# Two attention blocks with feed-forward and layer norms over paired sequences

A Trainium2 kernel in raw Bass, and a series of changes to it. Each change is traced through the code, then its result is given.

The kernel takes sixteen pairs of sequences through a causal self-attention `A`, a cross-attention with feed-forward layer `Bc`, and a second attention block `C` with an added side input. `PLAN` is one list of steps, and `run` lets each engine emit the steps it owns in that order, so each engine has its own program-ordered stream. PE writes products and transposes into the PSUM banks `J`, `E` and `X`; ScalarE and VectorE read them, and Pool works on SBUF buffers such as `S` and `P`. Block `C` works in `own[0]` up to `SPLIT` and then alternates with `own[1]`, which reuses buffers of `A`. Counting semaphores, raised by one step per pair or half and awaited with values computed from `n`, order the engines.

## The inputs

The reference program's inputs, by name, type and shape:

~~~text
x: float32 [32, 64, 128]
ctx_1024: float32 [32, 64, 128]
fside_Bx16xSxS2_0: float32 [32, 16, 64, 64]
L0_xattn_Wq1: float32 [16, 128, 8]
L0_xattn_Wk1: float32 [16, 128, 8]
L0_xattn_Wv1: float32 [16, 128, 8]
L0_xattn_Wq2: float32 [16, 128, 8]
L0_xattn_Wk2: float32 [16, 128, 8]
L0_xattn_Wv2: float32 [16, 128, 8]
L0_xattn_ln1_g: float32 [128]
L0_xattn_ln1_b: float32 [128]
L0_xattn_ln2_g: float32 [128]
L0_xattn_ln2_b: float32 [128]
L0_xattn_ln3_g: float32 [128]
L0_xattn_ln3_b: float32 [128]
L0_xattn_fc1_w: float32 [128, 128]
L0_xattn_fc1_b: float32 [128]
L0_xattn_fc2_w: float32 [128, 128]
L0_xattn_fc2_b: float32 [128]
L1_xattn_wq: float32 [128, 1024]
L1_xattn_bq: float32 [1024]
L1_xattn_wk: float32 [128, 1024]
L1_xattn_bk: float32 [1024]
L1_xattn_wv: float32 [128, 1024]
L1_xattn_bv: float32 [1024]
L1_xattn_wo: float32 [1024, 128]
L1_xattn_bo: float32 [128]
L1_xattn_ln_g: float32 [128]
L1_xattn_ln_b: float32 [128]
~~~

## The kernel

This version passes the check below. Parts that the changes do not touch are left out, as marked.

~~~python
from contextlib import ExitStack
import numpy as np
import concourse.bass as bass
from concourse import mybir
F32 = mybir.dt.float32
BF16 = mybir.dt.bfloat16
F32R = mybir.dt.float32r
ALU = mybir.AluOpType
ACT = mybir.ActivationFunctionType
AX = mybir.AxisListType
P = 128
B, S, D, H = 32, 64, 128, 16
PAIRS = B // 2
DK0 = D // H
DK1 = 64
HD = H * DK1
J = H // 2
HALF = H * S // 2
QSCALE = 0.5 * float(DK1) ** -0.5
EPS0, EPS1 = 1e-5, 1e-6
BIG = -1e30
SLOT = 16
FIRST = 4
RING = 6
SPLIT = 12
WARM = 6
COOL = 6
CONST = dict(ident=P, hmask=H, rmask=H // 2, bsel=2, trow=1, own=2, power=1, eps0=1, eps1=1)
def by_half(fs):
    f = fs.reshape(PAIRS, 2, J, 2, S, S)
    halves = [np.stack([f[:, b, :, c ^ b] for b in range(2)], axis=2) for c in range(2)]
    return np.stack(halves, axis=1).transpose(0, 1, 4, 2, 3, 5).reshape(B * S, H * S)
def constants():
    p = np.arange(P)
    c = {
        "ident": np.eye(P),
        "hmask": p[:, None] // DK0 == np.arange(H)[None],
        "rmask": (p[:, None] % S) // DK0 == np.arange(H // 2)[None],
        "bsel": p[:, None] // S == np.arange(2)[None],
        "trow": p[:, None] % S,
        "own": np.where(p[:, None] // S == np.arange(2)[None], p[:, None] % S, 2 * S),
        "power": np.full((P, 1), -0.5),
        "eps0": np.full((P, 1), EPS0),
        "eps1": np.full((P, 1), EPS1),
    }
    return np.concatenate([c[k].astype(np.float32) for k in CONST], axis=1)
def bass_two_blocks(nc, consts, columns, x, xT, ctxn, ctxT, fs, Wq1, Wk1, Wv1, Wq2, Wk2, Wv2, fc1T, fc2T,
                    vecs, fc1b, wq, wk, wv, wo, bq, bk, bv, out):
    with ExitStack() as stack:
        def sb(name, shape, dt=F32):
            return stack.enter_context(nc.sbuf_tensor(name, shape, dt))
        def ps(name, banks=1):
            return stack.enter_context(nc.psum_tensor(name, [P, banks * HALF], F32))
        def sem(name):
            return stack.enter_context(nc.semaphore(name))
# ... lines 56 to 65 left out
        W = {}
# ... lines 67 to 70 left out
        VEC = ("ln1_g", "ln1_b", "ln2_g", "ln2_b", "ln3_g", "ln3_b", "ln_g", "ln_b", "bo", "fc2_b")
        vec_sb = sb("vec_sb", [P, len(VEC), D])
        vec = {n: vec_sb[:, k, :] for k, n in enumerate(VEC)}
        fc1b_sb = sb("fc1b_sb", [P, 1])
        bq_sb, bk_sb, bv_sb = (sb(n, [P, J]) for n in ("bq_sb", "bk_sb", "bv_sb"))
        bq8 = sb("bq8", [P, J])
        obias = sb("obias", [P, D])
        xTs, cTs = sb("xTs", [P, PAIRS * P]), sb("cTs", [P, PAIRS * P])
        xs, cs = sb("xs", [P, PAIRS, D]), sb("cs", [P, PAIRS, D])
        am0, m0s = sb("am0", [P, PAIRS]), sb("m0s", [P, PAIRS])
        w_self, w_columns, w_vecs, w_block0, w_ffn, w_keys, w_values, w_queries, w_out = (
            sem(n) for n in ("w_self", "w_columns", "w_vecs", "w_block0", "w_ffn", "w_keys", "w_values", "w_queries", "w_out"))
        s_xT, s_xs, s_cs, s_cT = ([sem(f"{n}_{k}") for k in range(2)] for n in ("s_xT", "s_xs", "s_cs", "s_cT"))
        s_m0, ready, bvo_ready, bq_ready, blank_ready, warmed = (
            sem(n) for n in ("s_m0", "ready", "bvo_ready", "bq_ready", "blank_ready", "warmed"))
        class Chain:
            pass
        def attention(name):
            a = Chain()
            a.J, a.EE = ps(name + "_J"), ps(name + "_E", 2)
            a.E, a.X = a.EE[:, 0:HALF], a.EE[:, HALF:2 * HALF]
            a.qk = sb(name + "_qk", [P, 2, P])
            a.kblk = sb(name + "_kblk", [P, H // 2, P])
            a.q0 = sb(name + "_q0", [P, 2, H])
            a.nz = sb(name + "_nz", [P, P], BF16)
            a.off = sb(name + "_off", [P, 2, S], mybir.dt.uint8)
            a.mx = sb(name + "_mx", [P, H])
# ... lines 98 to 147 left out
        am1, m1 = sb("am1", [P, 1]), [sb(f"m1_{k}", [P, 1]) for k in range(2)]
        x2T, hT, ffn = sb("x2T", [P, P]), sb("hT", [P, P]), Bc.J[:, 3 * P:4 * P]
        s_am, s_cm, s_xt, s_xts = (sem(n) for n in ("s_am", "s_cm", "s_xt", "s_xts"))
        s_f1, s_f1s, s_f2, s_f2s, s_f3, s_ffn = (sem(n) for n in ("s_f1", "s_f1s", "s_f2", "s_f2s", "s_f3", "s_ffn"))
        C = Chain()
        C.EE = ps("C_E", 2)
        f = [sb(f"f{k}", [P, H * S]) for k in range(2)]
        cT_hi, cT_lo = ([sb(f"{n}{k}", [P, FIRST * P], F32R) for k in range(2)] for n in ("cT_hi", "cT_lo"))
        wk_hi, wk_lo, wv_hi, wv_lo = (sb(n, [P, HD], F32R) for n in ("wk_hi", "wk_lo", "wv_hi", "wv_lo"))
        kT = [sb(f"kT{k}", [P, J, FIRST * P]) for k in range(2)]
        V = [sb(f"C_V{k}", [P, HD]) for k in range(FIRST)]
        x3r = sb("x3r", [P, D])
        own = [Chain(), Chain()]
        for k, o in enumerate(own):
            o.EE = (C.EE, A.EE)[k]
            o.E = [o.EE[:, b * HALF:(b + 1) * HALF] for b in range(2)]
            o.S = A.S if k else sb("Sc", [P, H * S])
            o.P = A.S if k else sb("Pc", [P, H * S])
            o.PT = A.PT if k else sb("PTc", [P, H * S])
            o.qT = A.kblk if k else sb("qT", [P, J, P])
            o.zT = (wk_sb if k else sb("C_zT", [P, HD]))[:].rearrange("p (j b c) -> p j b c", b=2, c=S)
            o.x3T = sb(f"x3T{k}", [P, P])
            o.mx, o.den, o.rd = (sb(f"C_{nm}{k}", [P, H]) for nm in ("mx", "den", "rd"))
        def place(n):
            return own[n % 2 if n >= SPLIT else 0]
        def before(n):
            if n <= SPLIT:
                return n - 1
            return n - 2 if n > SPLIT + 1 else -1
        def key_bank(n, g):
            return (A.E, A.X)[g] if n >= 2 * FIRST else own[0].E[g]
        def value_bank(n, m):
            return (Bc.E, Bc.X)[m] if n >= FIRST else own[0].E[m]
        C.s_fl = [sem(f"C_fl{k}") for k in range(2)]
        C.s_k = sem("C_k")
        C.s_chi, C.s_clo, C.s_whi, C.s_wlo = (sem("C_" + n) for n in ("chi", "clo", "whi", "wlo"))
        C.s_ks = sem("C_ks")
        C.s_v = sem("C_v")
        C.s_vs = sem("C_vs")
        C.s_x3t = sem("C_x3t")
        C.s_x3ts = sem("C_x3ts")
# ... lines 189 to 205 left out
        def heads(ap):
            return ap.rearrange("p (h t) -> p h t", t=S)
        def run(steps):
            for chain, step, n in PLAN:
                fn = steps.get(chain + "." + step)
                if fn:
                    fn(n)
        def cols(t, n):
            return t[:, n * P:(n + 1) * P]
        block = stack.enter_context(nc.Block())
        @block.sync
        def _(sp):
# ... lines 218 to 234 left out
            sp.dma_start(cst[:], consts).then_inc(w_self, 16)
            sp.dma_start(iota[:], columns.to_broadcast([P, S])).then_inc(w_columns, 16)
            sp.dma_start(wk_sb[:], wk).then_inc(w_keys, 16)
            load_cT(0, 0, FIRST)
            for t, ap in ((bk_sb, bk), (bq_sb, bq)):
                sp.dma_start(t[:], ap).then_inc(w_keys, 16)
            load_xT(0, 0, FIRST)
            sp.dma_start(wv_sb[:], wv).then_inc(w_values, 16)
            load_xs(0, 0, FIRST)
            sp.dma_start(vec_sb[:], vecs.rearrange("(o v) d -> o v d", o=1).to_broadcast([P, len(VEC), D])
# ... lines 245 to 249 left out
            for t, ap in ((W["fc1T"], fc1T), (W["fc2T"], fc2T), (fc1b_sb, fc1b)):
                sp.dma_start(t[:], ap).then_inc(w_ffn, 16)
            sp.dma_start(wo_sb[:], wo.rearrange("(j p) d -> p j d", p=P)).then_inc(w_out, 16)
            sp.dma_start(bv_sb[:], bv).then_inc(w_out, 16)
            sp.dma_start(wq_sb[:], wq).then_inc(w_queries, 16)
            load_xT(1, FIRST, PAIRS)
# ... lines 256 to 259 left out
            def next_f(n):
                if n + 2 < PAIRS:
                    load_f(n + 2)
            def store(n):
                sp.wait_ge(L4.s_out, n + 1)
                sp.dma_start(out[n * P:(n + 1) * P, :], osb[n % 2][:]).then_inc(s_st[n % 2], 16)
            run({"C.loadf": next_f, "C.store": store})
            for k in range(2):
                sp.wait_ge(s_st[k], 16 * PAIRS // 2)
        @block.tensor
        def _(pe):
            mm, tr = nc.tensor.matmul, nc.tensor.transpose
            def idle_products(to, count):
                for _ in range(count):
                    last = mm(to, blank[:, 0:P], blank[:], start=True, stop=True)
                return last
            def warm_first(n):
                if n >= WARM:
                    return
                idle_products(Bc.X[:, :], 2).then_inc(warmed, 1)
            def warm_last(n):
                if n >= COOL:
                    return
                pe.wait_ge(L2.s_xh, PAIRS)
                idle_products(Bc.X[:, :], 3)
            def bvo(n):
                if n:
                    return
                pe.wait_ge(w_out, 16 * 2)
                pe.wait_ge(C.s_vs, 2 * FIRST)
                for j in range(J):
                    last = mm(own[0].E[0][:, 0:D], bv_sb[:, j:j + 1].to_broadcast([P, P]), wo_sb[:, j],
                              start=(j == 0), stop=(j == J - 1))
                last.then_inc(bvo_ready, 1)
            def qkv(a, wqk):
                def step(n):
                    if a is A:
                        if n in (1, FIRST):
                            pe.wait_ge(s_xT[n // FIRST], 16)
                        if n:
                            pe.wait_ge(A.s_v, n)
                            pe.wait_ge(A.s_cut, 2 * n)
                        xq = xkv = cols(xTs, n)
                    else:
                        pe.wait_ge(s_xts, n + 1)
                        if n == 0:
                            pe.wait_ge(w_block0, 16 * 3)
                        xq, xkv = xc[:, 0], xc[:, 1]
                    mm(a.J[:, 0:P], wqk[0][:], xq, start=True, stop=True)
                    mm(a.J[:, P:2 * P], wqk[1][:], xkv, start=True, stop=True).then_inc(a.s_qkv, 1)
                return step
            def e0(a, wv1):
                def step(n):
                    pe.wait_ge(a.s_q0, n + 1)
                    xkv = cols(xTs, n) if a is A else xc[:, 1]
                    for b in range(2):
                        for r in range(2):
                            mm(a.J[S * r:S * r + S, 2 * P + S * b:2 * P + S * b + S], xkv[:, S * b:S * b + S],
                               wv1[:, S * r:S * r + S], start=True, stop=True)
                    for b in range(2):
                        last = mm(a.J[S * b:S * b + S, 0:H], a.qk[:, 1, S * b:S * b + S], a.q0[:, b], start=True,
                                  stop=True)
                    last.then_inc(a.s_e0, 1)
                return step
            def cnt(a):
                def step(n):
                    pe.wait_ge(a.s_nz, n + 1)
                    if n == 0:
                        pe.wait_ge(ready, 2)
                    for b in range(2):
                        mm(a.J[:, H + H * b:2 * H + H * b], ofb[:, b:b + 1].to_broadcast([P, P]), a.nz[:, 0:P:DK0],
                           start=True, stop=True)
                    mm(a.J[:, 3 * H:3 * H + 2], a.nz[:], ofb[:], start=True, stop=True).then_inc(a.s_cnt, 1)
                return step
            def energy(a, l, causal):
                def step(n):
                    pe.wait_ge(a.s_kblk, n + 1)
                    if a is Bc and n == 0:
                        pe.wait_ge(warmed, WARM)
                    if n:
                        pe.wait_ge(l.s_xh, n)
                    if a is A and n >= 2 * FIRST:
                        pe.wait_ge(C.s_ks, 2 * n + 2)
# ... lines 343 to 350 left out
                    if causal:
                        for hf, bank in enumerate((a.E, a.X)):
                            r = slice(S * hf, S * hf + S)
                            for b in range(2):
                                last = mm(bank[S * b:S * b + S, :], eye64[r, :],
                                          later[r, :].unsqueeze(1).to_broadcast([S, 8, S]),
                                          start=False, stop=True, skip_group_check=True)
                    last.then_inc(a.s_e, 1)
                return step
            def pt(a, hf):
                def step(n):
                    pe.wait_ge(a.s_p, 2 * n + 1 + hf)
                    bank = (a.E, a.X)[hf]
                    for j in range(4):
                        last = tr(bank[:, j * P:(j + 1) * P], a.S[:, (4 * hf + j) * P:(4 * hf + j + 1) * P], ident)
                    last.then_inc(a.s_pt, 1)
                return step
            def pv(a, hf):
                def step(n):
                    pe.wait_ge(a.s_pts, 2 * n + 1 + hf)
                    if hf == 0:
                        pe.wait_ge(a.s_v, n + 1)
                    for j in range(4 * hf, 4 * hf + 4):
                        for b in range(2):
                            q = 32 * (j % 4)
                            c = (j // 4) * P + S * b
                            last = mm(a.E[q:q + 32, c:c + S],
                                      a.V[n % 2][:, b, j].rearrange("p a c -> p (a c)"),
                                      a.PT[:, j * P + S * b:j * P + S * b + S], start=True, stop=True)
                    last.then_inc(a.s_zt, 1)
                return step
            def z(a):
                def step(n):
                    pe.wait_ge(a.s_zts, n + 1)
                    for c in range(2):
                        last = tr(a.X[:, c * P:(c + 1) * P], a.zT[:, c], ident)
                    last.then_inc(a.s_z, 1)
                return step
            def b_tr(n):
# ... lines 390 to 393 left out
                if n > 1:
                    pe.wait_ge(L3.s_xh, n - 1)
                tr(Bc.J[:, 0:P], x1[n % RING][:], ident)
                tr(Bc.J[:, P:2 * P], cm[:], ident).then_inc(s_xt, 1)
            def f1(n):
                pe.wait_ge(L2.s_out, n + 1)
                pe.wait_ge(Bc.s_v, min(n + 2, PAIRS))
                pe.wait_ge(Bc.s_cut, 2 * min(n + 2, PAIRS))
                tr(Bc.J[:, 0:P], x2[:], ident).then_inc(s_f1, 1)
            def f2(n):
                pe.wait_ge(s_f1s, n + 1)
                if n == 0:
                    pe.wait_ge(w_ffn, 16 * 3)
                mm(Bc.J[:, P:2 * P], W["fc1T"][:], x2T[:], start=True, stop=True).then_inc(s_f2, 1)
            def f3(n):
                pe.wait_ge(s_f2s, n + 1)
                mm(Bc.J[:, 2 * P:3 * P], hT[:], W["fc2T"][:], start=True, stop=True).then_inc(s_f3, 1)
            def c_k(g):
                def step(n):
# ... lines 413 to 421 left out
                    else:
                        pe.wait_ge(L1.s_xh, n)
                    hi, lo = (w[:, j * P:(j + 1) * P] for w in (wk_hi, wk_lo))
                    chi, clo = cT_hi[group % 2], cT_lo[group % 2]
                    to = key_bank(n, g)
                    mm(to, hi, chi[:], start=True, stop=False)
                    mm(to, lo, chi[:], start=False, stop=False)
                    mm(to, hi, clo[:], start=False, stop=True).then_inc(C.s_k, 1)
                return step
            def c_v(m):
                def step(n):
# ... lines 433 to 438 left out
                    else:
                        pe.wait_ge(L2.s_xh, n)
                    if n == 0:
                        pe.wait_ge(C.s_wlo, 2)
# ... lines 443 to 445 left out
                    mm(to, chi, hi, start=True, stop=False)
                    mm(to, chi, lo, start=False, stop=False)
                    mm(to, clo, hi, start=False, stop=True).then_inc(C.s_v, 1)
                return step
            def c_x3t(n):
                pe.wait_ge(L3.s_out, n + 1)
                if n == 0:
                    pe.wait_ge(C.s_vs, 2 * FIRST)
                elif n <= SPLIT:
                    pe.wait_ge(C.s_s, 2 * n)
                elif n == SPLIT + 1:
                    pe.wait_ge(L1.s_xh, PAIRS)
                else:
                    pe.wait_ge(C.s_zts, 2 * n - 2)
                tr(place(n).E[1][:, 0:P], h2[n % RING][:], ident).then_inc(C.s_x3t, 1)
            def c_q(g):
                def step(n):
                    pe.wait_ge(C.s_x3ts, n + 1)
                    if n == 0:
                        pe.wait_ge(w_queries, 16)
                        pe.wait_ge(bvo_ready, 2)
                    elif g == 0 and n > 1 and n != SPLIT + 1:
                        pe.wait_ge(L4.s_y, n - 1)
                    for j in range(4):
                        c = (4 * g + j) * P
                        last = mm(place(n).E[g][:, j * P:(j + 1) * P], wq_sb[:, c:c + P], place(n).x3T[:], start=True, stop=True)
                    last.then_inc(C.s_q, 1)
                return step
            def c_e(n):
                pe.wait_ge(C.s_qs, 2 * n + 2)
                if before(n) >= 0:
                    pe.wait_ge(C.s_zts, 2 * before(n) + 2)
                o = place(n)
                pe.wait_ge(C.s_ks, 2 * FIRST * (n // FIRST) + 2 * FIRST)
                keys = kT[n // FIRST % 2][:, :, n % FIRST * P:(n % FIRST + 1) * P]
                for j in range(J):
                    for hl in range(2):
                        r = slice(DK1 * hl, DK1 * hl + DK1)
                        for b in range(2):
                            last = mm(o.E[b][S * (hl ^ b):S * (hl ^ b) + S, j * S:(j + 1) * S], o.qT[r, j, S * b:S * b + S],
                                      keys[r, j, S * b:S * b + S], start=True, stop=True)
                last.then_inc(C.s_e, 1)
            def c_pt(g):
                def step(n):
# ... lines 490 to 496 left out
                    for j in range(4):
                        c = (4 * g + j) * P
                        last = tr(place(n).E[g][:, j * P:(j + 1) * P], place(n).P[:, c:c + P], ident)
                    last.then_inc(C.s_pt, 1)
                return step
            def c_zt(n):
# ... lines 503 to 505 left out
                for j in range(J):
                    for hl in range(2):
                        for b in range(2):
                            r, v, c = slice(S * b, S * b + S), (2 * j + hl) * DK1, j * P + S * (hl ^ b)
                            last = mm(o.E[b][DK1 * hl:DK1 * hl + DK1, j * S:(j + 1) * S], V[n % FIRST][r, v:v + DK1],
                                      o.PT[r, c:c + S], start=True, stop=True)
                last.then_inc(C.s_zt, 1)
            def c_o(n):
                pe.wait_ge(C.s_zts, 2 * n + 2)
                if n < SPLIT:
                    pe.wait_ge(C.s_s, 2 * n + 4)
                for j in range(J):
                    last = mm(place(n).E[0][:, 0:D], place(n).zT[:, j].rearrange("p b c -> p (b c)"), wo_sb[:, j],
                              start=(j == 0), stop=(j == J - 1))
                last.then_inc(C.s_o, 1)
            steps = {"K.warm": warm_first, "L.warm": warm_last, "B.tr": b_tr, "B.f1": f1, "B.f2": f2, "B.f3": f3, "C.x3t": c_x3t, "C.e": c_e, "C.zt": c_zt, "C.o": c_o, "C.bvo": bvo,
                     "A.qkv": qkv(A, [W[n] for n in ("Wq1", "Wk1")]), "A.e": energy(A, L1, True),
# ... lines 523 to 525 left out
            for nm, a in (("A", A), ("B", Bc)):
                steps |= {nm + ".e0": e0(a, W["Wv1" if a is A else "Wv2"]), nm + ".cnt": cnt(a), nm + ".pt_0": pt(a, 0), nm + ".pt_1": pt(a, 1),
                          nm + ".pv_0": pv(a, 0), nm + ".pv_1": pv(a, 1), nm + ".z": z(a)}
            pe.wait_ge(blank_ready, 1)
            idle_products(Bc.X[:, :], 7)
            pe.wait_ge(w_self, 16 * 5)
# ... lines 532 to 535 left out
                def step(n):
                    act.wait_ge(a.s_qkv, n + 1)
                    if n:
                        act.wait_ge(a.s_e, n)
                    act.copy(a.qk[:].rearrange("p a c -> p (a c)"), a.J[:, 0:2 * P]).then_inc(a.s_qk, 1)
                return step
            def exp(a, hf):
                def step(n):
                    act.wait_ge(a.s_sub, 2 * n + 1 + hf)
                    v = a.S[:, hf * HALF:(hf + 1) * HALF]
                    act.activation(v, v, ACT.Exp, scale=float(DK0) ** -0.5).then_inc(a.s_p, 1)
                return step
            def pts(a, hf):
                def step(n):
                    act.wait_ge(a.s_pt, 2 * n + 1 + hf)
                    act.copy(a.PT[:, hf * HALF:(hf + 1) * HALF], (a.E, a.X)[hf][:, :]).then_inc(a.s_pts, 1)
                return step
            def zts(a):
                def step(n):
                    act.wait_ge(a.s_zt, 2 * n + 2)
                    act.copy(a.zT[:].rearrange("p a c -> p (a c)"), a.E[:, 0:2 * P]).then_inc(a.s_zts, 1)
# ... lines 557 to 596 left out
                def step(n):
                    group, j = n // FIRST, 2 * (n % FIRST) + g
                    act.wait_ge(C.s_k, 2 * n + 1 + g)
                    if group > 1 and j == 0:
                        act.wait_ge(C.s_e, FIRST * (group - 1))
                    act.activation(kT[group % 2][:, j], key_bank(n, g), ACT.Identity, bias=bk_sb[:, j:j + 1]
                                   ).then_inc(C.s_ks, 1)
                return step
            def vs(m):
                def step(n):
                    act.wait_ge(C.s_v, 2 * n + 1 + m)
                    if m == 0 and n >= FIRST:
                        act.wait_ge(C.s_zt, n - FIRST + 1)
                    act.copy(V[n % FIRST][:, m * HALF:(m + 1) * HALF], value_bank(n, m)).then_inc(C.s_vs, 1)
                return step
            def c_zts(r):
                def step(n):
                    act.wait_ge(C.s_zt, n + 1)
                    if r == 0 and before(n) >= 0:
                        act.wait_ge(C.s_o, before(n) + 1)
                    act.copy(place(n).zT[:, :, r], place(n).E[r].rearrange("p (j c) -> p j c", c=S)).then_inc(C.s_zts, 1)
# ... lines 618 to 622 left out
                def step(n):
                    act.wait_ge(C.s_q, 2 * n + 1 + g)
                    if n == 0:
                        act.wait_ge(bq_ready, 1)
                    for j in range(4):
                        last = act.activation(place(n).qT[:, 4 * g + j], place(n).E[g][:, j * P:(j + 1) * P], ACT.Identity,
                                              bias=bq8[:, 4 * g + j:4 * g + j + 1], scale=QSCALE)
                    last.then_inc(C.s_qs, 1)
                return step
            def c_exp(g):
                def step(n):
                    act.wait_ge(C.s_sub, 2 * n + 1 + g)
                    act.activation(place(n).P[:, g * HALF:(g + 1) * HALF], place(n).S[:, g * HALF:(g + 1) * HALF],
                                   ACT.Exp, scale=2.0).then_inc(C.s_p, 1)
                return step
            def c_pts(g):
                def step(n):
                    act.wait_ge(C.s_pt, 2 * n + 1 + g)
                    if before(n) >= 0:
                        act.wait_ge(C.s_zt, before(n) + 1)
                    act.copy(place(n).PT[:, g * HALF:(g + 1) * HALF], place(n).E[g]).then_inc(C.s_pts, 1)
# ... lines 644 to 654 left out
        def _(dve):
# ... lines 656 to 693 left out
                def step(n):
                    dve.wait_ge(a.s_qk, n + 1)
                    first = a.J[:, 0:P].rearrange("p (b s) -> p b s", b=2)[:, :, 0:1]
                    tt(a.q0[:], at["hmask"].unsqueeze(1).to_broadcast([P, 2, H]), first.to_broadcast([P, 2, H]),
                       ALU.mult).then_inc(a.s_q0, 1)
                return step
            def nz(a):
                def step(n):
                    dve.wait_ge(a.s_e0, n + 1)
                    ts(a.nz[:].rearrange("p (h k) -> p h k", k=DK0),
                       a.J[:, 0:H].unsqueeze(2).to_broadcast([P, H, DK0]), 0.0, None, ALU.not_equal).then_inc(a.s_nz, 1)
                return step
            def cutk(a):
                def step(n):
                    dve.wait_ge(a.s_cnt, n + 1)
                    k = a.qk[:, 1].rearrange("p (b t) -> p b t", b=2)
                    tt(a.off[:], iota[:].unsqueeze(1).to_broadcast([P, 2, S]),
                       a.J[:, 3 * H:3 * H + 2].unsqueeze(2).to_broadcast([P, 2, S]), ALU.is_ge).then_inc(a.s_cut, 1)
                    dve.wait_ge(a.s_cut, 2 * n + 1)
                    k0 = a.J[:, P:2 * P].rearrange("p (b t) -> p b t", b=2)[:, :, 0:1]
                    dve.copy_predicated(k[:, :, 1:S], a.off[:, :, 1:S], k0.to_broadcast([P, 2, S - 1])
                                        ).then_inc(a.s_cut, 1)
                return step
            def v(a):
                def step(n):
                    dve.wait_ge(a.s_cnt, n + 1)
                    if n > 1:
                        dve.wait_ge(a.s_zt, 2 * n - 2)
                    t = a.V[n % 2][:].rearrange("p b j r c -> p (b j) r c")
                    tt(t[:, :, :, DK0], a.J[:, H:3 * H].rearrange("p (q r) -> p q r", r=2),
                       at["own"].unsqueeze(1).to_broadcast([P, H, 2]), ALU.is_gt).then_inc(a.s_vk, 1)
                    dve.wait_ge(a.s_vk, n + 1)
                    tt(t[:, :, :, 0:DK0],
                       a.J[:, 2 * P:3 * P].rearrange("p (q k) -> p q k", k=DK0).unsqueeze(2).to_broadcast([P, H, 2, DK0]),
                       t[:, :, :, DK0:DK0 + 1].to_broadcast([P, H, 2, DK0]), ALU.mult).then_inc(a.s_v, 1)
                return step
            def maximum(a, hf):
                def step(n):
                    dve.wait_ge(a.s_e, n + 1)
                    m = a.mx[:, 8 * hf:8 * hf + 8]
                    dve.tensor_reduce(m, heads((a.E, a.X)[hf][:, :]), AX.X, ALU.max).then_inc(a.s_max, 1)
                return step
            def sub(a, hf):
                def step(n):
                    m = a.mx[:, 8 * hf:8 * hf + 8]
                    dve.wait_ge(a.s_max, 2 * n + 1 + hf)
                    tt(heads(a.S[:, hf * HALF:(hf + 1) * HALF]), heads((a.E, a.X)[hf][:, :]),
                       m.unsqueeze(2).to_broadcast([P, 8, S]), ALU.subtract).then_inc(a.s_sub, 1)
                return step
            def zn(a):
                def step(n):
                    dve.wait_ge(a.s_z, n + 1)
                    zv = a.X[:, 0:2 * P].rearrange("p (h c) -> p h c", c=SLOT)
                    m = m0s[:, n:n + 1] if a is A else m1[n % 2][:, 0:1]
                    dve.reciprocal(a.rd[:], zv[:, :, DK0]).then_inc(a.s_zn, 1)
                    if a is A:
                        dve.wait_ge(s_m0, 2 * (n // FIRST) + 2)
                    dve.wait_ge(a.s_zn, 2 * n + 1)
                    dve.scalar_tensor_tensor(a.zn.rearrange("p (h k) -> p h k", k=DK0), zv[:, :, 0:DK0], m,
                                             a.rd[:].unsqueeze(2).to_broadcast([P, H, DK0]),
                                             ALU.mult, ALU.mult).then_inc(a.s_zn, 1)
                return step
            def y(a, l):
                def step(n):
                    dve.wait_ge(a.s_zn, 2 * n + 2)
                    tt(l.y, a.zn, xs[:, n] if a is A else x1[n % RING][:], ALU.add).then_inc(l.s_y, 1)
                return step
            def stats(l):
                def step(n):
                    dve.wait_ge(l.s_y, n + 1)
                    dve.bn_stats(l.st[:], l.y).then_inc(l.s_st, 1)
                    dve.wait_ge(l.s_st, 2 * n + 1)
                    if n:
                        dve.wait_ge(l.s_rstd, 2 * n)
                    dve.bn_aggr(l.mv[:], l.st[:]).then_inc(l.s_st, 1)
                return step
            def xh(l):
                def step(n):
                    dve.wait_ge(l.s_rstd, 2 * n + 2)
                    if n:
                        dve.wait_ge(l.s_xg, n)
                    if l is L4:
                        dve.scalar_tensor_tensor(l.xh[:], l.y, l.mv[:, 0:1], l.rstd[:].to_broadcast([P, D]),
                                                 ALU.subtract, ALU.mult).then_inc(l.s_xh, 1)
                    else:
                        ts(l.xh[:], l.y, l.mv[:, 0:1], l.rstd[:, 0:1], ALU.subtract, ALU.mult).then_inc(l.s_xh, 1)
# ... lines 780 to 807 left out
                def step(n):
                    sc = place(n).S[:, g * HALF:(g + 1) * HALF]
                    dve.wait_ge(C.s_s, 2 * n + 1 + g)
                    dve.tensor_reduce(place(n).mx[:, 8 * g:8 * g + 8], heads(sc), AX.X, ALU.max).then_inc(C.s_max, 1)
                return step
            def den(g):
                def step(n):
                    dve.wait_ge(C.s_p, 2 * n + 1 + g)
                    d = place(n).den[:, 8 * g:8 * g + 8]
                    dve.tensor_reduce(d, heads(place(n).P[:, g * HALF:(g + 1) * HALF]), AX.X, ALU.add).then_inc(C.s_den, 1)
                    dve.wait_ge(C.s_den, 2 * n + 1 + g)
                    dve.reciprocal(place(n).rd[:, 8 * g:8 * g + 8], d).then_inc(C.s_rd, 1)
                return step
            def c_y(n):
                dve.wait_ge(C.s_o, n + 1)
                dve.wait_ge(C.s_x3r, n + 1)
                if n:
                    dve.wait_ge(L4.s_xh, n)
                tt(L4.y, place(n).E[0][:, 0:D], x3r[:], ALU.add).then_inc(L4.s_y, 1)
            steps = {"A.m0": m0, "B.am": b_am, "B.y3": b_y3, "C.y": c_y, "C.obias": c_obias, "C.wlo": wlo, "C.wvlo": wvlo,
                     "A.y": y(A, L1), "B.y": y(Bc, L2)}
# ... lines 829 to 838 left out
        def _(pool):
            tt, ts = pool.tensor_tensor, pool.tensor_scalar
            def kblk(a):
                def step(n):
                    pool.wait_ge(a.s_cut, 2 * n + 2)
                    tt(a.kblk[:], a.qk[:, 1].unsqueeze(1).to_broadcast([P, 8, P]),
                       at["rmask"].unsqueeze(2).to_broadcast([P, 8, P]), ALU.mult).then_inc(a.s_kblk, 1)
                return step
            def rstd(l):
                def step(n):
                    pool.wait_ge(l.s_st, 2 * n + 2)
                    tt(l.ve[:], l.mv[:, 1:2], at[l.eps], ALU.add).then_inc(l.s_rstd, 1)
                    pool.wait_ge(l.s_rstd, 2 * n + 1)
                    tt(l.rstd[:], l.ve[:], at["power"], ALU.pow).then_inc(l.s_rstd, 1)
                return step
            def gb(l, out_of, *free, stored=False):
                def step(n):
                    if n == 0:
                        pool.wait_ge(w_vecs, 16)
                    pool.wait_ge(l.s_xh, n + 1)
                    if n:
                        pool.wait_ge(l.s_out, n)
                    tt(l.xg[:], l.xh[:], l.g, ALU.mult).then_inc(l.s_xg, 1)
                    pool.wait_ge(l.s_xg, n + 1)
                    for readers, per, back in free:
                        if n >= back:
                            pool.wait_ge(readers, per * (n + 1 - back))
                    if stored and n > 1:
                        pool.wait_ge(s_st[n % 2], 16 * (n // 2))
                    tt(out_of(n), l.xg[:], l.b, ALU.add).then_inc(l.s_out, 1)
                return step
            def x3c(n):
                pool.wait_ge(L3.s_out, n + 1)
                if n:
                    pool.wait_ge(L4.s_y, n)
                else:
                    pool.wait_ge(bvo_ready, 2)
                tt(x3r[:], h2[n % RING][:], obias[:], ALU.add).then_inc(C.s_x3r, 1)
            def clo(n):
                if n % FIRST:
                    return
                pool.wait_ge(C.s_chi, n // FIRST + 1)
                k = n // FIRST % 2
                tt(cT_lo[k][:], cTs[:, n * P:(n + FIRST) * P], cT_hi[k][:], ALU.subtract).then_inc(C.s_clo, 1)
            def c_sub(g):
                def step(n):
                    pool.wait_ge(C.s_max, 2 * n + 1 + g)
                    v = heads(place(n).S[:, g * HALF:(g + 1) * HALF])
                    tt(v, v, place(n).mx[:, 8 * g:8 * g + 8].unsqueeze(2).to_broadcast([P, 8, S]),
                       ALU.subtract).then_inc(C.s_sub, 1)
                return step
            def nrm(g):
                def step(n):
                    pool.wait_ge(C.s_rd, 2 * n + 1 + g)
                    pr = heads(place(n).P[:, g * HALF:(g + 1) * HALF])
                    tt(pr, pr, place(n).rd[:, 8 * g:8 * g + 8].unsqueeze(2).to_broadcast([P, 8, S]),
                       ALU.mult).then_inc(C.s_nrm, 1)
                return step
            steps = {"C.x3c": x3c, "C.clo": clo, "C.sub_0": c_sub(0), "C.sub_1": c_sub(1), "C.nrm_0": nrm(0), "C.nrm_1": nrm(1),
                     "A.kblk": kblk(A), "B.kblk": kblk(Bc),
                     "A.gb": gb(L1, lambda n: x1[n % RING][:], (L2.s_y, 1, RING)),
                     "B.gb": gb(L2, lambda n: x2[:], (L3.s_y, 1, 1)),
                     "B.3gb": gb(L3, lambda n: h2[n % RING][:], (C.s_x3r, 1, RING), (C.s_x3t, 1, RING)),
                     "C.gb": gb(L4, lambda n: osb[n % 2][:], stored=True)}
            for k, l in (("A.", L1), ("B.", L2), ("B.3", L3), ("C.", L4)):
                steps[k + "rstd"] = rstd(l)
            pool.wait_ge(w_self, 16 * 5)
            run(steps)
PLAN = """
K.warm#0 A.qkv#0 K.warm#1 A.qk#0 A.q0#0 A.e0#0 A.nz#0 A.cnt#0 C.whi#0 K.warm#2 A.cut#0 A.v#0 C.chi#0 K.warm#3
A.kblk#0 K.warm#4 C.wlo#0 A.qkv#1 C.clo#0 C.wvhi#0 A.e#0 C.k_0#0 A.qk#1 A.max_0#0 A.max_1#0 C.k_1#0 C.ks_0#0
# ... lines 910 to 915 left out
C.ks_0#4 A.z#1 C.k_1#4 A.zn#1 C.k_0#5 A.y#1 C.ks_1#4 A.st#1 A.qkv#3 C.ks_0#5 B.nz#0 C.k_1#5 A.rstd#1 C.k_0#6
A.xh#1 C.ks_1#5 A.gb#1 B.cnt#0 A.e#2 B.cut#0 B.v#0 B.kblk#0 B.am#1 K.warm#5 A.qk#3 C.k_1#6 A.max_0#2 B.cm#1
C.ks_0#6 A.q0#3 B.tr#1 A.sub_0#2 A.e0#3 B.xts#1 A.max_1#2 C.ks_1#6 B.e#0 A.nz#3 A.exp_0#2 A.sub_1#2 A.cnt#3
B.qkv#1 B.max_0#0 A.exp_1#2 A.pt_0#2 B.max_1#0 B.qk#1 A.pt_1#2 A.pts_0#2 B.sub_0#0 C.k_0#7 A.pts_1#2 B.sub_1#0
B.exp_0#0 A.pv_0#2 A.pv_1#2 B.q0#1 A.v#3 B.e0#1 A.zts#2 A.cut#3 B.exp_1#0 A.z#2 B.pt_0#0 A.kblk#3 A.zn#2
B.pt_1#0 B.pts_0#0 B.nz#1 C.k_1#7 A.y#2 B.pts_1#0 A.st#2 B.cnt#1 C.ks_0#7 B.pv_0#0 B.cut#1 B.pv_1#0 A.rstd#2
C.v_0#1 B.v#1 B.zts#0 C.ks_1#7 B.kblk#1 A.xh#2 B.z#0 C.vs_0#1 A.e#3 B.zn#0 B.y#0 B.st#0 A.qkv#4 A.max_0#3
B.rstd#0 C.v_1#1 A.max_1#3 C.v_0#2 C.vs_1#1 B.xh#0 A.sub_0#3 A.qk#4 B.gb#0 B.e#1 C.vs_0#2 A.q0#4 A.sub_1#3
A.exp_0#3 A.gb#2 B.f1#0 C.v_1#2 B.max_0#1 B.f1s#0 A.exp_1#3 B.max_1#1 B.f2#0 A.pt_0#3 B.f2s#0 B.sub_0#1
A.pt_1#3 C.vs_1#2 B.sub_1#1 B.f3#0 B.exp_0#1 C.v_0#3 B.y3#0 B.exp_1#1 B.pt_0#1 A.pts_0#3 B.3st#0 B.pt_1#1
A.pts_1#3 B.am#2 B.3rstd#0 A.e0#4 B.pts_0#1 A.pv_0#3 B.pts_1#1 A.nz#4 A.pv_1#3 B.3xh#0 B.pv_0#1 B.cm#2 A.m0#4
B.pv_1#1 B.3gb#0 A.zts#3 A.cnt#4 B.tr#2 B.zts#1 A.z#3 A.cut#4 C.v_1#3 B.xts#2 C.vs_0#3 A.zn#3 A.kblk#4 B.z#1
C.vs_1#3 B.qkv#2 A.y#3 B.zn#1 C.bvo#0 B.qk#2 A.st#3 B.q0#2 B.y#1 A.rstd#3 B.st#1 A.v#4 B.rstd#1 B.e0#2 A.xh#3
C.obias#0 A.gb#3 A.qkv#5 B.nz#2 B.xh#1 B.cnt#2 C.x3t#0 B.cut#2 A.e#4 B.gb#1 C.x3ts#0 B.v#2 B.kblk#2 B.am#3
B.f1#1 A.qk#5 C.q_0#0 A.max_0#4 B.f1s#1 A.max_1#4 B.f2#1 C.q_1#0 A.sub_0#4 B.f2s#1 C.x3c#0 C.qs_0#0 A.sub_1#4
B.f3#1 B.e#2 B.y3#1 A.exp_0#4 A.q0#5 B.3st#1 A.exp_1#4 A.e0#5 B.max_0#2 C.qs_1#0 B.3rstd#1 A.pt_0#4 B.max_1#2
A.pt_1#4 A.pts_0#4 B.sub_0#2 C.e#0 B.cm#3 B.3xh#1 B.exp_0#2 B.sub_1#2 B.3gb#1 A.pts_1#4 B.tr#3 C.fadd_0#0
A.pv_0#4 B.exp_1#2 A.pv_1#4 C.fadd_1#0 B.xts#3 B.pt_0#2 A.zts#4 C.max_0#0 B.pt_1#2 C.loadf#0 B.pts_0#2 A.z#4
A.nz#5 C.x3t#1 C.sub_0#0 B.pts_1#2 C.max_1#0 B.qkv#3 A.cnt#5 A.zn#4 B.pv_0#2 B.qk#3 B.pv_1#2 C.sub_1#0 B.q0#3
A.cut#5 B.e0#3 B.zts#2 C.x3ts#1 A.y#4 C.exp_0#0 A.kblk#5 A.v#5 C.q_0#1 C.exp_1#0 B.nz#3 A.st#4 B.z#2 C.den_0#0
C.qs_0#1 B.cnt#3 A.qkv#6 C.q_1#1 A.rstd#4 C.den_1#0 C.nrm_0#0 A.xh#4 C.qs_1#1 B.zn#2 A.e#5 C.nrm_1#0 B.y#2
B.st#2 C.pt_0#0 B.cut#3 A.qk#6 B.rstd#2 C.pt_1#0 A.q0#6 A.max_0#5 C.pts_0#0 B.kblk#3 A.e0#6 C.pts_1#0
A.max_1#5 C.zt#0 B.v#3 B.xh#2 A.sub_0#5 B.gb#2 B.e#3 C.zts_0#0 A.nz#6 A.exp_0#5 A.sub_1#5 A.gb#4 A.cnt#6
C.zts_1#0 B.f1#2 B.max_0#3 A.pt_0#5 B.f1s#2 B.max_1#3 B.f2#2 A.pts_0#5 C.e#1 B.f2s#2 B.sub_0#3 A.exp_1#5
B.sub_1#3 B.exp_0#3 B.f3#2 A.cut#6 A.pt_1#5 B.exp_1#3 B.y3#2 B.pt_0#3 A.kblk#6 A.pts_1#5 B.pt_1#3 C.fadd_0#1
# ... lines 941 to 1041 left out
B.exp_0#14 C.zt#11 C.rstd#10 A.xh#15 B.exp_1#14 B.y3#13 A.gb#15 B.pt_0#14 C.zts_0#11 B.3st#13 B.pt_1#14
C.zts_1#11 B.am#15 B.3rstd#13 C.xh#10 C.e#12 B.cm#15 B.pts_0#14 B.3xh#13 B.pts_1#14 B.3gb#13 B.tr#15
C.fadd_0#12 B.pv_0#14 B.xts#15 B.pv_1#14 C.fadd_1#12 C.x3c#11 C.x3t#13 B.zts#14 B.qkv#15 C.max_0#12 C.x3ts#13
B.z#14 B.qk#15 C.o#11 B.zn#14 C.sub_0#12 C.max_1#12 C.exp_0#12 B.y#14 C.sub_1#12 B.q0#15 B.st#14 B.e0#15
C.den_0#12 C.q_0#13 B.rstd#14 C.exp_1#12 C.y#11 B.nz#15 B.xh#14 B.cnt#15 C.q_1#13 C.qs_0#13 C.st#11 B.gb#14
B.cut#15 C.v_0#15 C.den_1#12 C.qs_1#13 B.kblk#15 C.v_1#15 B.v#15 C.vs_0#15 C.e#13 C.vs_1#15 C.nrm_0#12 B.e#15
C.fadd_0#13 C.nrm_1#12 C.max_0#13 B.f1#14 C.pt_0#12 B.f1s#14 B.max_0#15 B.f2#14 C.sub_0#13 C.pts_0#12
C.pt_1#12 B.max_1#15 B.f2s#14 C.pts_1#12 C.rstd#11 B.sub_0#15 B.f3#14 C.exp_0#13 C.zt#12 B.sub_1#15 C.gb#10
B.exp_0#15 C.den_0#13 B.exp_1#15 B.pt_0#15 C.x3c#12 C.store#10 C.zts_0#12 B.y3#14 B.pt_1#15 C.nrm_0#13
B.pts_0#15 B.3st#14 B.pts_1#15 B.pv_0#15 C.fadd_1#13 B.3rstd#14 C.zts_1#12 B.pv_1#15 C.xh#11 C.loadf#13
C.pt_0#13 B.zts#15 B.3xh#14 C.loadf#12 C.max_1#13 B.z#15 B.3gb#14 C.pts_0#13 C.o#12 C.store#9 B.zn#15
C.sub_1#13 B.y#15 B.st#15 C.x3t#14 B.rstd#15 C.y#12 C.x3ts#14 C.exp_1#13 C.st#12 C.q_0#14 C.x3c#13 B.xh#15
C.den_1#13 B.gb#15 C.q_1#14 C.qs_0#14 C.nrm_1#13 B.f1#15 L.warm#4 B.f1s#15 B.f2#15 C.rstd#12 C.pt_1#13
B.f2s#15 C.gb#11 B.f3#15 C.pts_1#13 C.qs_1#14 B.y3#15 C.zt#13 C.store#11 B.3st#15 C.e#14 B.3rstd#15 C.zts_0#13
C.zts_1#13 B.3xh#15 C.o#13 C.fadd_0#14 B.3gb#15 C.xh#12 C.max_0#14 C.fadd_1#14 C.sub_0#14 C.x3t#15 C.y#13
C.x3ts#15 C.max_1#14 C.q_0#15 C.exp_0#14 C.sub_1#14 C.den_0#14 C.q_1#15 C.qs_0#15 C.nrm_0#14 L.warm#2
C.exp_1#14 L.warm#5 C.qs_1#15 C.gb#12 C.den_1#14 C.pt_0#14 C.st#13 C.pts_0#14 C.nrm_1#14 C.e#15 C.rstd#13
C.pt_1#14 C.fadd_0#15 L.warm#0 C.pts_1#14 C.max_0#15 C.zt#14 C.fadd_1#15 C.sub_0#15 C.max_1#15 L.warm#3
C.zts_0#14 C.xh#13 C.sub_1#15 C.exp_0#15 L.warm#1 C.zts_1#14 C.den_0#15 C.x3c#14 C.exp_1#15 C.o#14 C.nrm_0#15
C.den_1#15 C.nrm_1#15 C.pt_0#15 C.y#14 C.st#14 C.pts_0#15 C.pt_1#15 C.rstd#14 C.pts_1#15 C.gb#13 C.zt#15
C.xh#14 C.store#13 C.gb#14 C.zts_0#15 C.store#12 C.zts_1#15 C.o#15 C.x3c#15 C.store#14 C.y#15 C.st#15
C.rstd#15 C.xh#15 C.gb#15 C.store#15
""".split()
PLAN = [(w[0], w[2:w.index("#")], int(w[w.index("#") + 1:])) for w in PLAN]
_OUT = ((B, S, D), "float32")
def kernel(**inputs):
    import concourse.bacc as _bacc
    from concourse.bass_utils import run_bass_kernel_spmd as _run
    g = {k: np.asarray(v) for k, v in inputs.items()}
    L0 = {k[9:]: v for k, v in g.items() if k.startswith("L0_xattn_")}
    L1 = {k[9:]: v for k, v in g.items() if k.startswith("L1_xattn_")}
    T = B * S
    x, c, fs = g["x"], g["ctx_1024"], g["fside_Bx16xSxS2_0"]
    def col(v):
        return v.reshape(J, P).T
# ... lines 1077 to 1092 left out
    for name, a in arrays.items():
        a = np.ascontiguousarray(a)
        named[f"in_{name}"] = a
        args.append(nc.dram_tensor(f"in_{name}", a.shape, mybir.dt.from_np(a.dtype), kind="ExternalInput").ap())
    args.append(nc.dram_tensor("out_0", (T, D), F32, kind="ExternalOutput").ap())
# ... lines 1098 to 1101 left out
~~~

## The check

Each version is built for the chip and then run in the instruction-level simulator with its race detector on. The run must end, and the outputs must be finite and agree with the reference within bounds. A version can fail by a data race (a PSUM bank conflict among them), a semaphore race, a deadlock, NaN or inf, wrong values, a read of memory that it has not written, or a refusal by the build. The simulator fills memory that was never written with NaN and refuses most reads of bytes that still belong to an earlier tile.

## Change 1, to the kernel above

~~~diff
--- before.py
+++ after.py
@@ -455,8 +455,10 @@
                     pe.wait_ge(C.s_s, 2 * n)
                 elif n == SPLIT + 1:
                     pe.wait_ge(L1.s_xh, PAIRS)
+                elif n < PAIRS - 1:
+                    pe.wait_ge(C.s_zts, 2 * n - 2)
                 else:
-                    pe.wait_ge(C.s_zts, 2 * n - 2)
+                    pe.wait_ge(L2.s_xh, PAIRS)
                 tr(place(n).E[1][:, 0:P], h2[n % RING][:], ident).then_inc(C.s_x3t, 1)
             def c_q(g):
                 def step(n):
@@ -464,7 +466,7 @@
                     if n == 0:
                         pe.wait_ge(w_queries, 16)
                         pe.wait_ge(bvo_ready, 2)
-                    elif g == 0 and n > 1 and n != SPLIT + 1:
+                    elif g == 0 and n > 1 and n not in (SPLIT + 1, PAIRS - 1):
                         pe.wait_ge(L4.s_y, n - 1)
                     for j in range(4):
                         c = (4 * g + j) * P
~~~

For the last pair, `c_x3t` waits for `L2.s_xh` to reach `PAIRS` instead of for `C.s_zts`, and `c_q` no longer waits on `L4.s_y`. Two things are to be checked: whether `c_zts` has finished reading `own[1].E[1]` for pair 13 before `c_x3t` writes it for pair 15, and whether `c_y` has read pair 13's result from `own[1].E[0]` before `c_q` overwrites it.

`place(13)` and `place(15)` are both `own[1]`, so `E[0]` is `A.E` and `E[1]` is `A.X`. `c_zts` reads pair 13's `E[1]` and brings `C.s_zts` to 28. On PE, `C.o#13` stands before `C.x3t#15`, and `c_o` opens with `pe.wait_ge(C.s_zts, 2 * n + 2)`, which is 28 for 13. PE passes that count before pair 15's transpose, so `E[1]` is free.

`c_o` for 13 then writes `own[1].E[0][:, 0:D]`; `c_y` reads it on VectorE and raises `L4.s_y` to 14. `C.q_0#14` waits for 13 only, and `C.q_0#15` is now exempt. After `C.o#13`, PE meets `L3.s_out` and `L2.s_xh` at 16, then `C.s_x3ts` at 16. `B.xh#15` and `B.3xh#15` precede `C.y#13` on VectorE, so the first two counts can be full while that read is pending. The third reports a ScalarE copy out of `E[1]`, which says nothing of `c_y`.

Pair 15's first product in `c_q` therefore writes columns 0 to 127 of `A.E`, the very columns `c_y` reads, with no order between PE and VectorE. The Trainium skill's PSUM page says such accesses to one bank and quadrant are not arbitrated.

Verdict: it fails with a data race.

Result: the version failed with a data race.

~~~text
PsumBankConflict: PSUM bank conflict (core 0): PE WRITE(A_E) and the earlier DVE READ(A_E) both use PSUM bank 1, partitions 0-31, and nothing orders them: the earlier instruction is DVE instruction #812 and engine PE is only synchronized with DVE instructions through #807. Two engines may not access one 2048-byte PSUM bank within the same 32-partition quadrant at the same time, reads included and whether or not their bytes overlap (here partitions 0-127 on DVE and 0-127 on PE): the bank is one single-ported RAM per partition and the hardware does not arbitrate. On trn2 the NEFF runs to completion and NRT reports TRAINIUM_NC_ERROR_TYPE_PSUM_COLLISION (NRT_EXEC_COMPLETED_WITH_ERR, code 1004), a colliding read can return corrupted data and a colliding Activation or DVE write is mostly dropped; measured for every pairing of a PE write, an Activation read or write and a DVE read or write in one block, clean across quadrants and across banks. Order the two with a semaphore wait, or put them on different banks. (neuron-cc's scheduler fences such pairs, in a pass concourse does not run; Tile serializes the accesses to each PSUM bank.)
[cut]
~~~

## Change 2, to the kernel above

This one passes the check and is taken as given; a later change starts from it.

~~~diff
--- before.py
+++ after.py
@@ -25,7 +25,7 @@
 SPLIT = 12
 WARM = 6
 COOL = 6
-CONST = dict(ident=P, hmask=H, rmask=H // 2, bsel=2, trow=1, own=2, power=1, eps0=1, eps1=1)
+CONST = dict(ident=P, hmask=H, rmask=H // 2, bsel=2, trow=1, own=2, power=1, eps0=1, eps1=1, ones=1)
 def by_half(fs):
     f = fs.reshape(PAIRS, 2, J, 2, S, S)
     halves = [np.stack([f[:, b, :, c ^ b] for b in range(2)], axis=2) for c in range(2)]
@@ -36,6 +36,7 @@
         "ident": np.eye(P),
         "hmask": p[:, None] // DK0 == np.arange(H)[None],
         "rmask": (p[:, None] % S) // DK0 == np.arange(H // 2)[None],
+        "ones": np.ones((P, 1)),
         "bsel": p[:, None] // S == np.arange(2)[None],
         "trow": p[:, None] % S,
         "own": np.where(p[:, None] // S == np.arange(2)[None], p[:, None] % S, 2 * S),
@@ -81,8 +82,8 @@
         w_self, w_columns, w_vecs, w_block0, w_ffn, w_keys, w_values, w_queries, w_out = (
             sem(n) for n in ("w_self", "w_columns", "w_vecs", "w_block0", "w_ffn", "w_keys", "w_values", "w_queries", "w_out"))
         s_xT, s_xs, s_cs, s_cT = ([sem(f"{n}_{k}") for k in range(2)] for n in ("s_xT", "s_xs", "s_cs", "s_cT"))
-        s_m0, ready, bvo_ready, bq_ready, blank_ready, warmed = (
-            sem(n) for n in ("s_m0", "ready", "bvo_ready", "bq_ready", "blank_ready", "warmed"))
+        s_m0, ready, bvw_ready, bvo_ready, bq_ready, blank_ready, warmed = (
+            sem(n) for n in ("s_m0", "ready", "bvw_ready", "bvo_ready", "bq_ready", "blank_ready", "warmed"))
         class Chain:
             pass
         def attention(name):
@@ -874,6 +875,15 @@
                 else:
                     pool.wait_ge(bvo_ready, 2)
                 tt(x3r[:], h2[n % RING][:], obias[:], ALU.add).then_inc(C.s_x3r, 1)
+            def bvw(n):
+                pool.wait_ge(w_out, 16 * 2)
+                w = own[0].P
+                tt(w[:].rearrange("p (j d) -> p j d", d=D), wo_sb[:], bv_sb[:].unsqueeze(2).to_broadcast([P, J, D]),
+                   ALU.mult).then_inc(bvw_ready, 1)
+                pool.wait_ge(bvw_ready, 1)
+                tt(w[:, 0:4 * D], w[:, 0:4 * D], w[:, 4 * D:8 * D], ALU.add).then_inc(bvw_ready, 1)
+                pool.wait_ge(bvw_ready, 2)
+                tt(w[:, 0:2 * D], w[:, 0:2 * D], w[:, 2 * D:4 * D], ALU.add).then_inc(bvw_ready, 1)
             def clo(n):
                 if n % FIRST:
                     return
@@ -894,7 +904,7 @@
                     tt(pr, pr, place(n).rd[:, 8 * g:8 * g + 8].unsqueeze(2).to_broadcast([P, 8, S]),
                        ALU.mult).then_inc(C.s_nrm, 1)
                 return step
-            steps = {"C.x3c": x3c, "C.clo": clo, "C.sub_0": c_sub(0), "C.sub_1": c_sub(1), "C.nrm_0": nrm(0), "C.nrm_1": nrm(1),
+            steps = {"C.bvw": bvw, "C.x3c": x3c, "C.clo": clo, "C.sub_0": c_sub(0), "C.sub_1": c_sub(1), "C.nrm_0": nrm(0), "C.nrm_1": nrm(1),
                      "A.kblk": kblk(A), "B.kblk": kblk(Bc),
                      "A.gb": gb(L1, lambda n: x1[n % RING][:], (L2.s_y, 1, RING)),
                      "B.gb": gb(L2, lambda n: x2[:], (L3.s_y, 1, 1)),
@@ -925,7 +935,7 @@
 A.pt_1#3 C.vs_1#2 B.sub_1#1 B.f3#0 B.exp_0#1 C.v_0#3 B.y3#0 B.exp_1#1 B.pt_0#1 A.pts_0#3 B.3st#0 B.pt_1#1
 A.pts_1#3 B.am#2 B.3rstd#0 A.e0#4 B.pts_0#1 A.pv_0#3 B.pts_1#1 A.nz#4 A.pv_1#3 B.3xh#0 B.pv_0#1 B.cm#2 A.m0#4
 B.pv_1#1 B.3gb#0 A.zts#3 A.cnt#4 B.tr#2 B.zts#1 A.z#3 A.cut#4 C.v_1#3 B.xts#2 C.vs_0#3 A.zn#3 A.kblk#4 B.z#1
-C.vs_1#3 B.qkv#2 A.y#3 B.zn#1 C.bvo#0 B.qk#2 A.st#3 B.q0#2 B.y#1 A.rstd#3 B.st#1 A.v#4 B.rstd#1 B.e0#2 A.xh#3
+C.vs_1#3 B.qkv#2 A.y#3 B.zn#1 C.bvw#0 C.bvo#0 B.qk#2 A.st#3 B.q0#2 B.y#1 A.rstd#3 B.st#1 A.v#4 B.rstd#1 B.e0#2 A.xh#3
 C.obias#0 A.gb#3 A.qkv#5 B.nz#2 B.xh#1 B.cnt#2 C.x3t#0 B.cut#2 A.e#4 B.gb#1 C.x3ts#0 B.v#2 B.kblk#2 B.am#3
 B.f1#1 A.qk#5 C.q_0#0 A.max_0#4 B.f1s#1 A.max_1#4 B.f2#1 C.q_1#0 A.sub_0#4 B.f2s#1 C.x3c#0 C.qs_0#0 A.sub_1#4
 B.f3#1 B.e#2 B.y3#1 A.exp_0#4 A.q0#5 B.3st#1 A.exp_1#4 A.e0#5 B.max_0#2 C.qs_1#0 B.3rstd#1 A.pt_0#4 B.max_1#2
~~~

## Change 3, on top of change 2

~~~diff
--- before.py
+++ after.py
@@ -286,11 +286,11 @@
             def bvo(n):
                 if n:
                     return
-                pe.wait_ge(w_out, 16 * 2)
+                pe.wait_ge(bvw_ready, 3)
                 pe.wait_ge(C.s_vs, 2 * FIRST)
-                for j in range(J):
-                    last = mm(own[0].E[0][:, 0:D], bv_sb[:, j:j + 1].to_broadcast([P, P]), wo_sb[:, j],
-                              start=(j == 0), stop=(j == J - 1))
+                for j in range(2):
+                    last = mm(own[0].E[0][:, 0:D], at["ones"].to_broadcast([P, P]), own[0].P[:, j * D:(j + 1) * D],
+                              start=(j == 0), stop=(j == 1))
                 last.then_inc(bvo_ready, 1)
             def qkv(a, wqk):
                 def step(n):
~~~

The change makes `bvo` wait for `bvw_ready` instead of `w_out` and replaces its `J` products by two, of `ones` with blocks of `own[0].P`. Two things are to be checked: whether the two blocks left by `bvw`, summed over partitions, equal the former sum over `bv_sb` and `wo_sb`, and whether `bvo` has read `own[0].P` before `c_exp` writes pair 0 there.

`bvw` first stores the product of `wo_sb[:, j]` and column `j` of `bv_sb` as block `j` of `own[0].P`, for eight blocks of 128 columns. Its first add folds blocks 4 to 7 onto 0 to 3, its second folds 2 and 3 onto 0 and 1. Block 0 then holds j = 0, 2, 4, 6 and block 1 holds 1, 3, 5, 7. A product with `ones` as the stationary operand sums a block over its 128 partitions into every output row, and the `start` and `stop` flags accumulate the two blocks: the same sum over `j` and partition. `bvw_ready` reaches 3 only when the last add completes.

`C.bvo#0` precedes `C.q_0#0` on PE, and the Trainium skill's TensorE page states that matmuls start and complete in program order. `c_q` raises `C.s_q` to 1 after its four products; `C.qs_0#0` on ScalarE waits for that 1, and `C.exp_0#0` follows it on the same stream. `bvo` has therefore read both blocks before `c_exp` writes `own[0].P`.

Pool waited for `w_out` at 32 before raising `bvw_ready`, so PE's later reads of `wo_sb` in `c_o` remain ordered after its load.

Verdict: it passes the check.

Result: the version passed the check.

## Change 4, on top of change 3

~~~diff
--- before.py
+++ after.py
@@ -158,23 +158,25 @@
         kT = [sb(f"kT{k}", [P, J, FIRST * P]) for k in range(2)]
         V = [sb(f"C_V{k}", [P, HD]) for k in range(FIRST)]
         x3r = sb("x3r", [P, D])
-        own = [Chain(), Chain()]
+        own = [Chain(), Chain(), Chain()]
         for k, o in enumerate(own):
-            o.EE = (C.EE, A.EE)[k]
+            o.EE = (C.EE, A.EE, Bc.EE)[k]
             o.E = [o.EE[:, b * HALF:(b + 1) * HALF] for b in range(2)]
-            o.S = A.S if k else sb("Sc", [P, H * S])
-            o.P = A.S if k else sb("Pc", [P, H * S])
-            o.PT = A.PT if k else sb("PTc", [P, H * S])
-            o.qT = A.kblk if k else sb("qT", [P, J, P])
-            o.zT = (wk_sb if k else sb("C_zT", [P, HD]))[:].rearrange("p (j b c) -> p j b c", b=2, c=S)
+            o.S = (A.S, Bc.S)[k - 1] if k else sb("Sc", [P, H * S])
+            o.P = (A.S, Bc.S)[k - 1] if k else sb("Pc", [P, H * S])
+            o.PT = (A.PT, Bc.PT)[k - 1] if k else sb("PTc", [P, H * S])
+            o.qT = (A.kblk, Bc.kblk)[k - 1] if k else sb("qT", [P, J, P])
+            o.zT = ((wk_sb, wv_sb)[k - 1] if k else sb("C_zT", [P, HD]))[:].rearrange("p (j b c) -> p j b c", b=2, c=S)
             o.x3T = sb(f"x3T{k}", [P, P])
             o.mx, o.den, o.rd = (sb(f"C_{nm}{k}", [P, H]) for nm in ("mx", "den", "rd"))
         def place(n):
+            if n == PAIRS - 1:
+                return own[2]
             return own[n % 2 if n >= SPLIT else 0]
         def before(n):
             if n <= SPLIT:
                 return n - 1
-            return n - 2 if n > SPLIT + 1 else -1
+            return n - 2 if SPLIT + 1 < n < PAIRS - 1 else -1
         def key_bank(n, g):
             return (A.E, A.X)[g] if n >= 2 * FIRST else own[0].E[g]
         def value_bank(n, m):
@@ -281,8 +283,8 @@
             def warm_last(n):
                 if n >= COOL:
                     return
-                pe.wait_ge(L2.s_xh, PAIRS)
-                idle_products(Bc.X[:, :], 3)
+                pe.wait_ge(L3.s_xh, PAIRS)
+                idle_products(Bc.J[:, :], 3)
             def bvo(n):
                 if n:
                     return
@@ -456,8 +458,10 @@
                     pe.wait_ge(C.s_s, 2 * n)
                 elif n == SPLIT + 1:
                     pe.wait_ge(L1.s_xh, PAIRS)
+                elif n < PAIRS - 1:
+                    pe.wait_ge(C.s_zts, 2 * n - 2)
                 else:
-                    pe.wait_ge(C.s_zts, 2 * n - 2)
+                    pe.wait_ge(L2.s_xh, PAIRS)
                 tr(place(n).E[1][:, 0:P], h2[n % RING][:], ident).then_inc(C.s_x3t, 1)
             def c_q(g):
                 def step(n):
@@ -465,7 +469,7 @@
                     if n == 0:
                         pe.wait_ge(w_queries, 16)
                         pe.wait_ge(bvo_ready, 2)
-                    elif g == 0 and n > 1 and n != SPLIT + 1:
+                    elif g == 0 and n > 1 and n not in (SPLIT + 1, PAIRS - 1):
                         pe.wait_ge(L4.s_y, n - 1)
                     for j in range(4):
                         c = (4 * g + j) * P
@@ -1061,16 +1065,17 @@
 B.pts_0#15 B.3st#14 B.pts_1#15 B.pv_0#15 C.fadd_1#13 B.3rstd#14 C.zts_1#12 B.pv_1#15 C.xh#11 C.loadf#13
 C.pt_0#13 B.zts#15 B.3xh#14 C.loadf#12 C.max_1#13 B.z#15 B.3gb#14 C.pts_0#13 C.o#12 C.store#9 B.zn#15
 C.sub_1#13 B.y#15 B.st#15 C.x3t#14 B.rstd#15 C.y#12 C.x3ts#14 C.exp_1#13 C.st#12 C.q_0#14 C.x3c#13 B.xh#15
-C.den_1#13 B.gb#15 C.q_1#14 C.qs_0#14 C.nrm_1#13 B.f1#15 L.warm#4 B.f1s#15 B.f2#15 C.rstd#12 C.pt_1#13
-B.f2s#15 C.gb#11 B.f3#15 C.pts_1#13 C.qs_1#14 B.y3#15 C.zt#13 C.store#11 B.3st#15 C.e#14 B.3rstd#15 C.zts_0#13
-C.zts_1#13 B.3xh#15 C.o#13 C.fadd_0#14 B.3gb#15 C.xh#12 C.max_0#14 C.fadd_1#14 C.sub_0#14 C.x3t#15 C.y#13
-C.x3ts#15 C.max_1#14 C.q_0#15 C.exp_0#14 C.sub_1#14 C.den_0#14 C.q_1#15 C.qs_0#15 C.nrm_0#14 L.warm#2
-C.exp_1#14 L.warm#5 C.qs_1#15 C.gb#12 C.den_1#14 C.pt_0#14 C.st#13 C.pts_0#14 C.nrm_1#14 C.e#15 C.rstd#13
-C.pt_1#14 C.fadd_0#15 L.warm#0 C.pts_1#14 C.max_0#15 C.zt#14 C.fadd_1#15 C.sub_0#15 C.max_1#15 L.warm#3
-C.zts_0#14 C.xh#13 C.sub_1#15 C.exp_0#15 L.warm#1 C.zts_1#14 C.den_0#15 C.x3c#14 C.exp_1#15 C.o#14 C.nrm_0#15
-C.den_1#15 C.nrm_1#15 C.pt_0#15 C.y#14 C.st#14 C.pts_0#15 C.pt_1#15 C.rstd#14 C.pts_1#15 C.gb#13 C.zt#15
-C.xh#14 C.store#13 C.gb#14 C.zts_0#15 C.store#12 C.zts_1#15 C.o#15 C.x3c#15 C.store#14 C.y#15 C.st#15
-C.rstd#15 C.xh#15 C.gb#15 C.store#15
+C.den_1#13 B.gb#15 C.q_1#14 C.qs_0#14 C.nrm_1#13 B.f1#15 B.f1s#15 B.f2#15 C.rstd#12 C.pt_1#13 B.f2s#15 C.gb#11
+B.f3#15 C.pts_1#13 C.qs_1#14 B.y3#15 C.zt#13 C.store#11 B.3st#15 C.e#14 B.3rstd#15 C.zts_0#13 C.zts_1#13
+B.3xh#15 C.o#13 C.fadd_0#14 B.3gb#15 C.xh#12 C.max_0#14 C.fadd_1#14 C.sub_0#14 C.x3t#15 C.y#13 C.x3ts#15
+C.max_1#14 C.q_0#15 C.exp_0#14 C.sub_1#14 C.den_0#14 C.q_1#15 L.warm#0 C.qs_0#15 C.nrm_0#14 C.exp_1#14
+C.qs_1#15 C.gb#12 C.den_1#14 C.pt_0#14 C.st#13 C.pts_0#14 C.nrm_1#14 C.e#15 L.warm#1 C.rstd#13 C.pt_1#14
+L.warm#2 C.fadd_0#15 C.pts_1#14 C.max_0#15 C.zt#14 L.warm#3 C.fadd_1#15 C.sub_0#15 C.max_1#15 C.zts_0#14
+C.xh#13 C.sub_1#15 C.exp_0#15 C.zts_1#14 C.den_0#15 C.x3c#14 C.exp_1#15 C.o#14 L.warm#4 C.nrm_0#15 C.den_1#15
+C.nrm_1#15 C.pt_0#15 L.warm#5 C.y#14 C.st#14 C.pts_0#15 C.pt_1#15 L.warm#6 C.rstd#14 C.pts_1#15 C.gb#13
+C.zt#15 L.warm#7 C.xh#14 C.store#13 C.gb#14 C.zts_0#15 C.store#12 C.zts_1#15 C.o#15 C.x3c#15 C.store#14 C.y#15
+C.st#15 C.rstd#15 C.xh#15 C.gb#15 C.store#15 L.warm#8 L.warm#9 L.warm#10 L.warm#11 L.warm#12 L.warm#13
+L.warm#14 L.warm#15
 """.split()
 PLAN = [(w[0], w[2:w.index("#")], int(w[w.index("#") + 1:])) for w in PLAN]
 _OUT = ((B, S, D), "float32")
~~~

The change runs the last pair in a third place built on `Bc`'s buffers and `wv_sb`, revises its waits, and moves the idle products of `warm_last` to `Bc.J`. Two things are to be checked: whether earlier uses of `Bc.EE`, `Bc.S`, `Bc.PT`, `Bc.kblk` and `wv_sb` end before pair 15 writes them, and whether `L3.s_xh` at `PAIRS` covers the last read of `Bc.J`.

`c_x3t` for 15 now writes `Bc.X` after `L2.s_xh` reaches 16. Behind that count stand `L2.s_rstd` and `L2.s_st` at 32, `L2.s_y` at 16, `Bc.s_zn` at 32, then `Bc.s_z` and `Bc.s_zts` at 16. `Bc`'s transposes, copies and products in `E` and `X` for pair 15 have thus ended. So has `vs` for pair 15, which reads both banks through `value_bank`: `C.vs_0#15` and `C.vs_1#15` precede `B.zts#15` on ScalarE's in-order stream. Pair 15's writes follow on from there: `Bc.kblk` behind `C.s_q` at 31, `Bc.S` with the scores `c_e` leaves in `E`, `Bc.PT` behind `C.s_pt` at 31, `wv_sb` behind `C.s_zt` at 16. The split of `wv_sb` into `wv_hi` and `wv_lo` was over at `C.s_wlo` 2, which PE awaited in `c_v` for pair 0.

In `Bc.J`, `f1` for 15 waits for `Bc.s_v` at 16 and `Bc.s_cut` at 32, `f2` for `s_f1s` at 16, `f3` for `s_f2s` at 16. `f3`'s result passes through `L3`'s norm, whose `xh` raises `L3.s_xh` to 16; of `Bc`'s PSUM banks, `own[2]` takes only `Bc.EE`. The first `L.warm` follows `C.x3t#15` on PE, which waited for `L3.s_out` at 16, raised by `gb` after `L3.s_xh` 16. The idle products neither stall nor meet a reader.

Verdict: it passes the check.

Result: the version passed the check.
